# A change to a kernel

A Trainium2 kernel in Tile. Each change is traced through the code before it is run; then its result is given, and at the end why.

## The inputs

The reference program's inputs, by name, type and shape:

~~~text
L0_attn_a_x: float32 [16, 512, 256]
L0_attn_a_Wq: float32 [256, 256]
L0_attn_a_bq: float32 [256]
L0_attn_a_Wk: float32 [256, 256]
L0_attn_a_bk: float32 [256]
L0_attn_a_Wv: float32 [256, 256]
L0_attn_a_bv: float32 [256]
L0_attn_a_Wo: float32 [256, 256]
L0_attn_a_bo: float32 [256]
L0_attn_b_Wqkv: float32 [256, 768]
L0_attn_b_Wout: float32 [256, 256]
L0_attn_b_bout: float32 [256]
L0_ffn_w_gate: int32 [768, 256]
L0_ffn_w_up: int32 [768, 256]
L0_ffn_w_down: int32 [256, 768]
~~~

## The kernel

This version passes the check below.

~~~python
from contextlib import ExitStack
import concourse.bass as bass
import concourse.tile as tile
from concourse import mybir
from concourse.masks import make_identity
from concourse._compat import with_exitstack
F32 = mybir.dt.float32
I32 = mybir.dt.int32
AF = mybir.ActivationFunctionType
ALU = mybir.AluOpType
AX = mybir.AxisListType
PSUM = bass.MemoryType.PSUM
P = 128
S = 512
D = 256
H = 16
DH = 16
FF = 768
NT = S // P
NC = D // P
NF = FF // P
HALF = 32
NG = 4
WIN = P + 2 * HALF
W = NG + WIN
KC = W // 2
STARTS = [min(max(P * t - HALF, 0), S - WIN) for t in range(NT)]
SCALE = 0.25
DEQUANT = 1.0 / 127.0
EPS = 1e-5
MASKED = -1.0e30
C_PAR = 0
C_HEAD = C_PAR + 2
C_PERM = C_HEAD + 8
C_COS = C_PERM + P
C_SIN = C_COS + S
C_MASK = C_SIN + S
C_ALL = C_MASK + NT * W
G_MASK = 0
G_DIAG = G_MASK + NT * W
G_SEL = G_DIAG + D
G_ALL = G_SEL + NG
U = 64
NU = S // U
KP = HALF + S + HALF
SCORES = "scores"
SCORES_SLOT = 2.6
B_SLOTS = 89.0
A_WORK = 50.0
F_WORK = 31.0
SWAP = [i ^ 1 for i in range(32)]
@with_exitstack
def kernel_body(
    ctx: ExitStack,
    tc: tile.TileContext,
    x: bass.AP,
    wq: bass.AP,
    wk: bass.AP,
    wv: bass.AP,
    wo: bass.AP,
    bqk: bass.AP,
    bv: bass.AP,
    bo: bass.AP,
    wqkv: bass.AP,
    wout: bass.AP,
    bout: bass.AP,
    w_gate: bass.AP,
    w_up: bass.AP,
    w_down: bass.AP,
    c_all: bass.AP,
    c_glob: bass.AP,
    c_spread: bass.AP,
    out: bass.AP,
):
    nc = tc.nc
    B = x.shape[0]
    const = ctx.enter_context(tc.tile_pool(name="const", bufs=1))
    xpool = ctx.enter_context(tc.tile_pool(name="xpool", bufs=4))
    w1 = ctx.enter_context(tc.tile_pool(name="w1", bufs=1))
    w2 = ctx.enter_context(tc.tile_pool(name="w2", bufs=2))
    w3 = ctx.enter_context(tc.tile_pool(name="w3", bufs=3))
    ps_s = ctx.enter_context(tc.tile_pool(name="ps_s", bufs=1, space=PSUM))
    ps_y = ctx.enter_context(tc.tile_pool(name="ps_y", bufs=1, space=PSUM))
    ps_u = ctx.enter_context(tc.tile_pool(name="ps_u", bufs=3, space=PSUM))
    def load_x(b):
        t = xpool.tile([P, NT, D], F32, tag="x", name=f"x_{b}")
        nc.sync.dma_start(t, x[b].rearrange("(t p) d -> p t d", p=P))
        return t
    x_next = load_x(0)
    ident = const.tile([P, P], F32, tag="ident", name="ident")
    make_identity(nc, ident)
    masks = const.tile([P, C_PERM], F32, tag="masks", name="masks")
    nc.scalar.dma_start(masks, c_all[:, 0:C_PERM])
    perm = w1.tile([P, P], F32, tag="db", name="perm")
    nc.scalar.dma_start(perm, c_all[:, C_PERM : C_PERM + P])
    cos = const.tile([P, S], F32, tag="cos", name="cos")
    nc.scalar.dma_start(cos, c_all[:, C_COS : C_COS + S])
    sins = const.tile([P, S], F32, tag="sins", name="sins")
    nc.scalar.dma_start(sins, c_all[:, C_SIN : C_SIN + S])
    cglob = const.tile([H * NG, G_ALL - G_DIAG], F32, tag="cglob", name="cglob")
    nc.scalar.dma_start(cglob, c_glob[:, G_DIAG:G_ALL])
    par_mask = masks[:, C_PAR : C_PAR + 2]
    head_mask = masks[:, C_HEAD : C_HEAD + 8]
    g_diag = cglob[:, 0:D]
    g_sel = cglob[:, D : D + NG]
    def load_w(ap, name, n=NC):
        t = const.tile([P, n, ap.shape[1]], F32, tag=name, name=name)
        nc.sync.dma_start(t, ap.rearrange("(c p) e -> p c e", p=P))
        return t
    wq_sb = load_w(wq, "wq_sb")
    wk_sb = load_w(wk, "wk_sb")
    wv_sb = load_w(wv, "wv_sb")
    wo_sb = load_w(wo, "wo_sb")
    bqk_sb = const.tile([P, 2, NC], F32, tag="bqk_sb", name="bqk_sb")
    nc.scalar.dma_start(bqk_sb, bqk)
    bv_sb = const.tile([P, NC], F32, tag="bv_sb", name="bv_sb")
    nc.scalar.dma_start(bv_sb, bv.rearrange("(c p) -> p c", p=P))
    bias_sb = {}
    for name, ap in (("bo", bo), ("bout", bout)):
        t = const.tile([P, D], F32, tag=name, name=name)
        nc.scalar.dma_start(t, ap.partition_broadcast(P))
        bias_sb[name] = t
    sign = const.tile([P, 1], F32, tag="sign", name="sign")
    nc.vector.tensor_reduce(sign, perm, AX.X, ALU.add, negate=True)
    nc.vector.tensor_scalar(sins, sins, sign, None, ALU.mult)
    mask3 = const.tile([P, 3, P], F32, tag="mask3", name="mask3")
    nc.gpsimd.memset(mask3, 0.0)
    for i in range(2):
        rows = mask3[U * i : U * i + U]
        for low in (True, False):
            nc.gpsimd.affine_select(
                out=rows,
                in_=rows,
                pattern=[[0, 3], [1 if low else -1, P]],
                compare_op=ALU.is_ge,
                fill=MASKED,
                base=0 if low else 2 * HALF,
                channel_multiplier=-1 if low else 1,
            )
    nc.gpsimd.memset(mask3[0:U, 0, 0 : HALF + NG], MASKED)
    nc.gpsimd.memset(mask3[U:P, 2, P - HALF : P], MASKED)
    def dequant(ap, name, n, by):
        raw = w1.tile([P, n, ap.shape[1]], I32, tag="ht", name=f"raw_{name}")
        nc.sync.dma_start(raw, ap.rearrange("(c p) e -> p c e", p=P))
        t = const.tile([P, n, ap.shape[1]], F32, tag=name, name=name)
        nc.vector.tensor_scalar(t, raw, by, None, ALU.mult)
        return t
    wg_sb = dequant(w_gate, "wg_sb", NC, DEQUANT)
    wu_sb = dequant(w_up, "wu_sb", NC, DEQUANT)
    wd_sb = dequant(w_down, "wd_sb", NF, 0.5 * DEQUANT)
    wqkv_sb = load_w(wqkv, "wqkv_sb")
    wout_sb = load_w(wout, "wout_sb")
    neg_half = const.tile([P, NT], F32, tag="neg_half", name="neg_half")
    nc.gpsimd.memset(neg_half, -0.5)
    va = const.tile([P, NT, H // 2, 3, DH], F32, tag="va", name="va")
    vb = const.tile([P, NT, H // 2, 3, DH], F32, tag="vb", name="vb")
    vw = [const.tile([P, NT, H // 2, 3, DH], F32, tag=f"vw{i}", name=f"vw{i}") for i in range(2)]
    kp = const.tile([P, NC, KP], F32, tag="kp", name="kp")
    for t in (va, vb, *vw, kp):
        nc.gpsimd.memset(t, 0.0)
    ps = ps_u.tile([P, S], F32, tag="u", name="ps_bo")
    for kc in range(NC):
        nc.tensor.matmul(
            ps[:, :D],
            bv_sb[:, kc : kc + 1].to_broadcast([P, P]),
            wo_sb[:, kc, :],
            start=(kc == 0),
            stop=(kc == NC - 1),
        )
    nc.vector.tensor_tensor(bias_sb["bo"], bias_sb["bo"], ps[:, :D], ALU.add)
    def normalize(xt, tag):
        stats = w2.tile([P, NT, 6], F32, tag="stats", name=f"stats_{tag}")
        mv = w2.tile([P, NT, 2], F32, tag="mv", name=f"mv_{tag}")
        for t in range(NT):
            nc.vector.bn_stats(stats[:, t, :], xt[:, t, :])
            nc.vector.bn_aggr(mv[:, t, :], stats[:, t, :])
        rstd = w2.tile([P, NT], F32, tag="rstd", name=f"rstd_{tag}")
        nc.gpsimd.tensor_scalar(rstd, mv[:, :, 1], EPS, None, ALU.add)
        nc.gpsimd.tensor_tensor(rstd, rstd, neg_half, ALU.pow)
        xn = w1.tile([P, NT, D], F32, tag="xn", name=f"xn_{tag}")
        for t in range(NT):
            nc.vector.tensor_scalar(
                xn[:, t, :],
                xt[:, t, :],
                mv[:, t, 0:1],
                rstd[:, t : t + 1],
                ALU.subtract,
                ALU.mult,
            )
        return xn
    def turned(xn, tag):
        xnt = w2.tile([P, NC, S], F32, tag="xnt", name=f"xnt_{tag}")
        for c in range(NC):
            ps = ps_u.tile([P, S], F32, tag="u", name=f"lt_{tag}_{c}")
            for t in range(NT):
                nc.tensor.transpose(
                    ps[:, t * P : (t + 1) * P], xn[:, t, c * P : (c + 1) * P], ident
                )
            if c == 0:
                nc.vector.tensor_copy(xnt[:, c, :], ps)
            else:
                nc.scalar.copy(xnt[:, c, :], ps)
        return xnt
    def add_bias(xt, name):
        nc.gpsimd.tensor_tensor(
            xt, xt, bias_sb[name].unsqueeze(1).to_broadcast([P, NT, D]), ALU.add
        )
    def project_out(xt, t, y_of, w_sb, n, tag):
        po = ps_u.tile([P, S], F32, tag="u", name=f"po_{tag}_{t}")
        for c in range(n):
            nc.tensor.matmul(
                po[:, :D], y_of(c), w_sb[:, c, :], start=(c == 0), stop=(c == n - 1)
            )
        nc.vector.tensor_tensor(xt[:, t, :], xt[:, t, :], po[:, :D], ALU.add)
    def values(dst, xnt, w_sb, lo, tag):
        for t in range(NT):
            ps = ps_u.tile([P, S], F32, tag="u", name=f"psv_{tag}_{t}")
            for kc in range(NC):
                nc.tensor.matmul(
                    ps[:, :D],
                    xnt[:, kc, t * P : (t + 1) * P],
                    w_sb[:, kc, lo : lo + D],
                    start=(kc == 0),
                    stop=(kc == NC - 1),
                )
            src = ps[:, :D].rearrange("p (g two d) -> p g two d", two=2, d=DH)
            if t % 2:
                nc.vector.tensor_copy(dst[:, t, :, 0::2, :], src)
            else:
                nc.scalar.copy(dst[:, t, :, 0::2, :], src)
            yield 0.9
    def channels(xnt, w_sb, lo, tag):
        ps = ps_u.tile([P, S], F32, tag="u", name=f"psc_{tag}")
        for kc in range(NC):
            nc.tensor.matmul(
                ps, w_sb[:, kc, lo : lo + P], xnt[:, kc, :], start=(kc == 0), stop=(kc == NC - 1)
            )
        return ps
    def by_channel(rden, n, pool, tag, name):
        rdc = pool.tile([P, n, H, DH], F32, tag=tag, name=name)
        nc.gpsimd.tensor_copy(rdc, rden.unsqueeze(3).to_broadcast([P, n, H, DH]))
        return rdc.rearrange("p n h d -> p n (h d)")
    def split_heads(dst, src, oc):
        for par in range(2):
            nc.vector.tensor_scalar(
                dst[:, par, oc, :], src, par_mask[:, par : par + 1], None, ALU.mult
            )
    def window_attention(b, xt, xnt):
        add_bias(xt, "bo")
        q = [w3.tile([P, S], F32, tag="tmp", name=f"q_{b}_{oc}") for oc in range(NC)]
        qp = w1.tile([P, 2, NC, S], F32, tag="qa", name=f"qa_{b}")
        for oc in range(NC):
            ps = channels(xnt, wk_sb, oc * P, f"ka{b}_{oc}")
            nc.scalar.activation(
                kp[:, oc, HALF : HALF + S], ps, AF.Identity, bias=bqk_sb[:, 1, oc : oc + 1]
            )
            ps = channels(xnt, wq_sb, oc * P, f"qa{b}_{oc}")
            nc.scalar.activation(q[oc], ps, AF.Identity, bias=bqk_sb[:, 0, oc : oc + 1])
            split_heads(qp, q[oc], oc)
            yield 3.6
        yield from values(va, xnt, wv_sb, 0, f"a{b}")
        nc.sync.dma_start(vw[0][HALF:P], va[0 : P - HALF])
        nc.sync.dma_start(vw[0][0:HALF, 1:NT], va[P - HALF : P, 0 : NT - 1])
        nc.sync.dma_start(vw[1][0 : P - HALF], va[HALF:P])
        nc.sync.dma_start(vw[1][P - HALF : P, 0 : NT - 1], va[0:HALF, 1:NT])
        kg = w1.tile([P, NC, 8, NG], F32, tag="kg", name=f"kg_{b}")
        for oc in range(NC):
            nc.gpsimd.tensor_tensor(
                kg[:, oc],
                kp[:, oc, HALF : HALF + NG].unsqueeze(1).to_broadcast([P, 8, NG]),
                head_mask.unsqueeze(2).to_broadcast([P, 8, NG]),
                ALU.mult,
            )
        sgp = ps_u.tile([P, NT, H * NG], F32, tag="u", name=f"sgp_{b}")
        for t in range(NT):
            for oc in range(NC):
                nc.tensor.matmul(
                    sgp[:, t, oc * 32 : oc * 32 + 32],
                    q[oc][:, t * P : (t + 1) * P],
                    kg[:, oc],
                    start=True,
                    stop=True,
                )
        sg = w1.tile([P, NT, 4, NC, 2 * NG], F32, tag="sg", name=f"sg_{b}")
        for oc in range(NC):
            nc.vector.tensor_copy(
                sg[:, :, :, oc, :],
                sgp[:, :, oc * 32 : oc * 32 + 32].rearrange("p t (j m) -> p t j m", j=4),
            )
        xg = w1.tile([P, NC, H, NG], F32, tag="xg", name=f"xg_{b}")
        nc.gpsimd.tensor_copy(xg, xnt[:, :, 0:NG].unsqueeze(2).to_broadcast([P, NC, H, NG]))
        vg_ps = ps_u.tile([P, S], F32, tag="u", name=f"vgp_{b}")
        for kc in range(NC):
            nc.tensor.matmul(
                vg_ps[: H * NG, :D],
                xg[:, kc],
                wv_sb[:, kc, :],
                start=(kc == 0),
                stop=(kc == NC - 1),
            )
        vg = w1.tile([H * NG, D], F32, tag="vg", name=f"vg_{b}")
        nc.vector.tensor_tensor(vg, vg_ps[: H * NG, :D], g_diag, ALU.mult)
        glob = global_queries(b, q)
        next(glob)
        yield 3.0
        def scores(t):
            mask = mask3[:, 0 if t == 0 else 2 if t == NT - 1 else 1, :]
            sc = w2.tile([P, 4, NC, 2, P + NG], F32, tag="sc", name=f"sc_{b}_{t}")
            flat = sc.rearrange("p j c two w -> p (j c two) w")
            small = w2.tile([P, 2, H], F32, tag="small", name=f"sm_{b}_{t}")
            rden = w2.tile([P, 1, H], F32, tag="rden_a", name=f"rda_{b}_{t}")
            kept[t] = sc, rden
            nc.vector.tensor_copy(
                flat[:, :, P:], sg[:, t].rearrange("p j c (two n) -> p (j c two) n", two=2)
            )
            ps = ps_s.tile([P, 4, NC, 2, P], F32, tag="s", name=f"sa_{b}_{t}")
            for oc in range(NC):
                for par in range(2):
                    for half in range(2):
                        for j in range(4):
                            rows = slice(32 * j, 32 * j + 32)
                            u = 2 * t + half
                            nc.tensor.matmul(
                                ps[U * half : U * half + U, j, oc, par, :],
                                qp[rows, par, oc, u * U : (u + 1) * U],
                                kp[rows, oc, u * U : u * U + P],
                                start=True,
                                stop=True,
                            )
            nc.vector.tensor_tensor(
                flat[:, :, 0:P],
                ps.rearrange("p j c two w -> p (j c two) w"),
                mask.unsqueeze(1).to_broadcast([P, H, P]),
                ALU.add,
            )
            for hs in (slice(0, H // 2), slice(H // 2, H)):
                part = flat[:, hs, :]
                nc.vector.tensor_reduce(small[:, 0, hs], part, AX.X, ALU.max, negate=True)
                nc.gpsimd.tensor_tensor(
                    part,
                    part,
                    small[:, 0, hs].unsqueeze(2).to_broadcast([P, H // 2, P + NG]),
                    ALU.add,
                )
                nc.scalar.activation(part, part, AF.Exp, scale=SCALE)
                nc.vector.tensor_reduce(small[:, 1, hs], part, AX.X, ALU.add)
            nc.vector.reciprocal(
                rden[:, 0, :].rearrange("p (c j two) -> p j c two", c=NC, j=4),
                small[:, 1, :].rearrange("p (j c two) -> p j c two", c=NC, j=4),
            )
        def weighted(t, at_last=None):
            sc, rden = kept.pop(t)
            pg_ps = ps_u.tile([P, S], F32, tag="u", name=f"pgp_{b}_{t}")
            pq = w2.tile([P, H * NG], F32, tag="pq", name=f"pq_{b}_{t}")
            for oc in range(NC):
                nc.gpsimd.tensor_copy(
                    pq[:, oc * 32 : oc * 32 + 32].rearrange("p (j two n) -> p j two n", j=4, n=NG),
                    sc[:, :, oc, :, P:],
                )
            nc.tensor.transpose(pg_ps[: H * NG, :P], pq, ident)
            rdc = by_channel(rden, 1, w1, "rdc", f"rdca_{b}_{t}")
            for oc in range(NC):
                nc.tensor.transpose(
                    pg_ps[:, (1 + oc) * P : (2 + oc) * P],
                    rdc[:, 0, oc * P : (oc + 1) * P],
                    ident,
                )
            pg = w2.tile([P, 1 + NC, P], F32, tag="pg", name=f"pgs_{b}_{t}")
            nc.vector.tensor_copy(pg[: H * NG, 0, :], pg_ps[: H * NG, :P])
            nc.scalar.copy(pg[:, 1:, :], pg_ps[:, P : 3 * P])
            db = pg[:, 1:, :]
            parts = [(oc, par) for oc in range(NC) for par in range(2)]
            pts = []
            def turn(oc, par):
                ps = ps_u.tile([P, 4, P], F32, tag="u", name=f"tp_{b}_{t}_{oc}_{par}")
                for j in range(4):
                    nc.tensor.transpose(ps[:, j, :], sc[:, j, oc, par, 0:P], ident)
                pt = w3.tile([P, 4, P], F32, tag="pt", name=f"pt_{b}_{t}_{oc}_{par}")
                if par:
                    nc.vector.tensor_copy(pt, ps)
                else:
                    nc.scalar.copy(pt, ps)
                pts.append(pt)
            turn(*parts[0])
            yield 1.2
            y_ps = ps_u.tile([P, NC, P], F32, tag="u", name=f"ya_{b}_{t}")
            for n, (oc, par) in enumerate(parts):
                if n == 0:
                    for c in range(NC):
                        nc.tensor.matmul(
                            y_ps[:, c, :],
                            vg[:, c * P : (c + 1) * P],
                            pg[: H * NG, 0, :],
                            start=(c == 0),
                            stop=False,
                            skip_group_check=True,
                        )
                for half in range(2):
                    for j in range(4):
                        nc.tensor.matmul(
                            y_ps[32 * j : 32 * j + 32, oc, U * half : U * half + U],
                            vw[half][:, t, 4 * oc + j, par : par + 2, :],
                            pts[n][:, j, U * half : U * half + U],
                            start=False,
                            stop=True,
                            skip_group_check=True,
                        )
                if n + 1 < len(parts):
                    turn(*parts[n + 1])
                if n == 2 and at_last:
                    at_last()
                if n + 1 < len(parts):
                    yield 1.4
            yt = w2.tile([P, NC, P], F32, tag="yta", name=f"yt_{b}_{t}")
            nc.vector.tensor_tensor(yt, y_ps, db, ALU.mult)
            if t == 0:
                nc.scalar.copy(yt[:, :, 0:NG], kept["glob"])
            kept[t] = yt
        def finish(t):
            yt = kept.pop(t)
            project_out(xt, t, lambda c: yt[:, c, :], wo_sb, NC, f"a{b}")
            yield 0.9
        kept = {}
        yield SCORES
        scores(0)
        yield 0.0
        next(glob)
        yield 0.5
        next(glob)
        yield 2.0
        for t in range(NT):
            if t + 1 < NT:
                yield SCORES
                scores(t + 1)
                yield 0.0
            yield from weighted(t, (lambda: kept.update(glob=next(glob))) if t == 0 else None)
            yield 1.4
            if t:
                yield from finish(t - 1)
        yield from finish(NT - 1)
    def global_queries(b, q):
        R = H * NG
        qg = w1.tile([P, NC, 8, NG], F32, tag="qg", name=f"qg_{b}")
        ps = ps_u.tile([P, S], F32, tag="u", name=f"gq_{b}")
        for oc in range(NC):
            nc.gpsimd.tensor_tensor(
                qg[:, oc],
                q[oc][:, 0:NG].unsqueeze(1).to_broadcast([P, 8, NG]),
                head_mask.unsqueeze(2).to_broadcast([P, 8, NG]),
                ALU.mult,
            )
            nc.tensor.matmul(
                ps[32 * oc : 32 * oc + 32, :],
                qg[:, oc],
                kp[:, oc, HALF : HALF + S],
                start=True,
                stop=True,
            )
        gp = w3.tile([R, S], F32, tag="tmp", name=f"gp_{b}")
        small = w1.tile([R, 4], F32, tag="gsmall", name=f"gsm_{b}")
        nc.vector.tensor_reduce(small[:, 0:1], ps[:R, :], AX.X, ALU.max)
        nc.vector.tensor_scalar(small[:, 1:2], small[:, 0:1], -SCALE, None, ALU.mult)
        nc.scalar.activation(
            gp, ps[:R, :], AF.Exp, bias=small[:, 1:2], scale=SCALE, accum_out=small[:, 2:3]
        )
        nc.vector.reciprocal(small[:, 3:4], small[:, 2:3])
        yield
        tp = ps_u.tile([P, NT, R], F32, tag="u", name=f"tg_{b}")
        for c in range(NT):
            nc.tensor.transpose(tp[:, c, :], gp[:, c * P : (c + 1) * P], ident[:R, :R])
        pg = w1.tile([P, NT, R], F32, tag="pgq", name=f"pgq_{b}")
        nc.scalar.copy(pg, tp)
        yield
        og = ps_u.tile([P, S], F32, tag="u", name=f"og_{b}")
        for c in range(NT):
            nc.tensor.matmul(
                og[:R, :D],
                pg[:, c, :],
                va[:, c, :, 0::2, :],
                start=(c == 0),
                stop=(c == NT - 1),
            )
        om = w1.tile([R, D], F32, tag="om", name=f"om_{b}")
        nc.vector.scalar_tensor_tensor(
            om, og[:R, :D], small[:, 3:4], g_diag, ALU.mult, ALU.mult
        )
        yield
        yp = ps_u.tile([P, NC, NG], F32, tag="u", name=f"yg_{b}")
        for oc in range(NC):
            nc.tensor.matmul(
                yp[:, oc, :], om[:, oc * P : (oc + 1) * P], g_sel, start=True, stop=True
            )
        yg = w1.tile([P, NC, NG], F32, tag="yg", name=f"ygs_{b}")
        nc.vector.tensor_copy(yg, yp)
        yield yg
    def feed_forward(b, xt, xnt, tag, between=lambda f: None):
        ht = w1.tile([P, NF, S], F32, tag="ht", name=f"ht_{tag}{b}")
        for f in range(NF):
            gate = channels(xnt, wg_sb, f * P, f"g{tag}{b}_{f}")
            th = w3.tile([P, S], F32, tag="tmp", name=f"th_{tag}{b}_{f}")
            nc.scalar.activation(th, gate, AF.Tanh, scale=0.5)
            nc.vector.scalar_tensor_tensor(th, th, 1.0, gate, ALU.add, ALU.mult)
            yield 1.7
            up = channels(xnt, wu_sb, f * P, f"u{tag}{b}_{f}")
            nc.vector.tensor_tensor(ht[:, f, :], th, up, ALU.mult)
            between(f)
            yield 1.7
        for t in range(NT):
            project_out(
                xt, t, lambda c: ht[:, c, t * P : (t + 1) * P], wd_sb, NF, f"{tag}{b}"
            )
            yield 2.6
    def rotary_attention(b, xt, xnt):
        add_bias(xt, "bout")
        yield 2.0
        yield from values(vb, xnt, wqkv_sb, 2 * D, f"b{b}")
        def rotated(dst, src, t1):
            nc.vector.stream_shuffle(t1, src, SWAP)
            nc.gpsimd.tensor_tensor(dst, src, cos, ALU.mult)
            nc.vector.tensor_tensor(t1, t1, sins, ALU.mult)
            nc.vector.tensor_tensor(dst, dst, t1, ALU.add)
        qp = w1.tile([P, 2, NC, S], F32, tag="qb", name=f"qb_{b}")
        qr = w1.tile([P, 2, NC, S], F32, tag="qr", name=f"qr_{b}")
        kt = w1.tile([P, NC, S], F32, tag="kt", name=f"kt_{b}")
        kr = w1.tile([P, NC, S], F32, tag="kr", name=f"kr_{b}")
        for oc in range(NC):
            tmp = w2.tile([P, 4, S], F32, tag="ptb", name=f"tmpb_{b}_{oc}")
            qt, qrt = tmp[:, 0, :], tmp[:, 1, :]
            ps = channels(xnt, wqkv_sb, oc * P, f"qb{b}_{oc}")
            nc.scalar.copy(qt, ps)
            split_heads(qp, qt, oc)
            rotated(qrt, qt, tmp[:, 2, :])
            split_heads(qr, qrt, oc)
            yield 1.5
            ps = channels(xnt, wqkv_sb, D + oc * P, f"kb{b}_{oc}")
            nc.scalar.copy(kt[:, oc, :], ps)
            rotated(kr[:, oc, :], kt[:, oc, :], tmp[:, 3, :])
            yield 1.5
        den = w1.tile([P, NT, H], F32, tag="den", name=f"den_{b}")
        for oc in range(NC):
            for par in range(2):
                for t in range(NT):
                    ps = ps_s.tile([P, 4, S], F32, tag="s", name=f"dn_{b}_{oc}_{par}_{t}")
                    for j in range(4):
                        rows = slice(32 * j, 32 * j + 32)
                        nc.tensor.matmul(
                            ps[:, j, :],
                            qp[rows, par, oc, t * P : (t + 1) * P],
                            kt[rows, oc, :],
                            start=True,
                            stop=True,
                        )
                    for j in range(4):
                        h = 8 * oc + 2 * j + par
                        nc.scalar.activation(
                            ps[:, j, :],
                            ps[:, j, :],
                            AF.Exp,
                            scale=SCALE,
                            accum_out=den[:, t, h : h + 1],
                        )
                    yield 3.2
        rden = w1.tile([P, NT, H], F32, tag="rden", name=f"rden_{b}")
        nc.vector.reciprocal(rden, den)
        db = w1.tile([P, NC, S], F32, tag="db", name=f"db_{b}")
        rdc = by_channel(rden, NT, w2, "ptb", f"rdcb_{b}")
        def turn_den(oc):
            bp = ps_u.tile([P, S], F32, tag="u", name=f"dbp_{b}_{oc}")
            for t in range(NT):
                nc.tensor.transpose(
                    bp[:, t * P : (t + 1) * P], rdc[:, t, oc * P : (oc + 1) * P], ident
                )
            nc.scalar.copy(db[:, oc, :], bp)
        yt = db
        strips = [slice(32 * j, 32 * j + 32) for j in range(4)]
        y_of = {}
        def numerators(oc, segments):
            tag = f"{b}_{oc}_{segments[0][0]}_{segments[0][1]}"
            ps = ps_s.tile([P, 4, S], F32, tag="s", name=f"nm_{tag}")
            for c, par, at in segments:
                n = S - c * P
                for j, rows in enumerate(strips):
                    nc.tensor.matmul(
                        ps[:, j, at : at + n],
                        kr[rows, oc, c * P : (c + 1) * P],
                        qr[rows, par, oc, c * P :],
                        start=True,
                        stop=True,
                    )
            pt = w2.tile([P, 4, S], F32, tag="ptb", name=f"ptb_{tag}")
            nc.scalar.activation(pt, ps, AF.Exp, scale=SCALE)
            for _, _, at in segments:
                nc.gpsimd.affine_select(
                    out=pt[:, :, at : at + P],
                    in_=pt[:, :, at : at + P],
                    pattern=[[0, 4], [1, P]],
                    compare_op=ALU.is_ge,
                    fill=0.0,
                    base=0,
                    channel_multiplier=-1,
                )
            return pt
        def products(oc, segments, pt):
            if oc not in y_of:
                y_of[oc] = ps_y.tile([P, S], F32, tag="y", name=f"yb_{b}_{oc}"), set()
            y_ps, seen = y_of[oc]
            for c, par, at in segments:
                n = S - c * P
                seen.add((c, par))
                for j, rows in enumerate(strips):
                    nc.tensor.matmul(
                        y_ps[rows, c * P :],
                        vb[:, c, 4 * oc + j, par : par + 2, :],
                        pt[:, j, at : at + n],
                        start=len(seen) == 1,
                        stop=len(seen) == 2 * NT,
                    )
            if len(seen) == 2 * NT:
                nc.vector.tensor_tensor(yt[:, oc, :], y_ps, db[:, oc, :], ALU.mult)
        fits = [[(0, 0, 0)], [(0, 1, 0)]]
        fits += [[(1, par, 0), (3, par, S - P)] for par in range(2)]
        fits += [[(2, 0, 0), (2, 1, S // 2)]]
        groups = [(oc, segments) for oc in range(NC) for segments in fits]
        pts = []
        for i, g in enumerate(groups):
            if i == 1:
                turn_den(0)
                turn_den(1)
            pts.append(numerators(*g))
            if i:
                products(*groups[i - 1], pts[i - 1])
            yield 2.0
        products(*groups[-1], pts[-1])
        yield 1.5
        for t in range(NT):
            project_out(
                xt, t, lambda c: yt[:, c, t * P : (t + 1) * P], wout_sb, NC, f"b{b}"
            )
            yield 1.0
    def chain(*parts):
        for p in parts:
            yield from p
    def store(b):
        nc.sync.dma_start(out[b].rearrange("(t p) d -> p t d", p=P), xs[b])
        yield 0.0
    def alone(work):
        for _ in work:
            pass
    def side_by_side(lead, lead_len, *streams):
        total = lead_len + NT * SCORES_SLOT * (len(streams) > 1)
        streams = [[0.0, *s, None] for s in streams]
        at = 0.0
        while True:
            waiting = [s for s in streams if s[3] == SCORES and s[0] <= at / total]
            if waiting:
                s = waiting[0]
                s[3] = None
                next(s[1])
                at += SCORES_SLOT
            else:
                step = next(lead, None)
                if step is None:
                    break
                at += step
            for s in streams:
                while s[0] < at / total and s[3] != SCORES:
                    step = next(s[1], None)
                    if step is None:
                        s[0] = 9.0
                    elif step == SCORES:
                        s[3] = SCORES
                    else:
                        s[0] += step / s[2]
        for s in streams:
            alone(s[1])
    xs = {0: x_next, 1: load_x(1)}
    xn = {}
    xnt = {}
    def norm(stage, b):
        xn[stage] = normalize(xs[b], f"{stage}{b}")
    def turn(stage, b):
        xnt[stage] = turned(xn[stage], f"{stage}{b}")
    def local(b, wait=0.0, rest=0.0):
        yield wait
        norm("a", b)
        yield 4.0
        turn("a", b)
        yield from window_attention(b, xs[b], xnt["a"])
        norm("f", b)
        yield 4.0
        turn("f", b)
        yield rest
    def rotary(b):
        turn("b", b)
        yield from rotary_attention(b, xs[b], xnt["b"])
    def feeds(b):
        if b + 1 < B:
            yield from feed_forward(b + 1, xs[b + 1], xnt["f"], "f")
        if b:
            norm("h", b - 1)
            yield 3.0
            turn("h", b - 1)
            yield from feed_forward(b - 1, xs[b - 1], xnt["h"], "h")
            yield from store(b - 1)
    with tc.manual_schedule(engines={mybir.EngineType.PE}):
        alone(local(0))
        side_by_side(
            feed_forward(0, xs[0], xnt["f"], "f"), F_WORK, (local(1), A_WORK)
        )
        for b in range(B):
            norm("b", b)
            if b + 2 < B:
                xs[b + 2] = load_x(b + 2)
            streams = []
            if b + 2 < B:
                wait, rest = 0.14 * A_WORK, 0.04 * A_WORK
                streams.append((local(b + 2, wait, rest), A_WORK + wait + rest))
            streams.append((feeds(b), F_WORK * ((b + 1 < B) + (b > 0)) + 3.0 * (b > 0)))
            side_by_side(rotary(b), B_SLOTS, *streams)
        norm("h", B - 1)
        turn("h", B - 1)
        alone(chain(feed_forward(B - 1, xs[B - 1], xnt["h"], "h"), store(B - 1)))
def _constants():
    import numpy as np
    p = np.arange(P)
    c_all = np.zeros((P, C_ALL), np.float32)
    for par in range(2):
        c_all[:, C_PAR + par] = (p // DH) % 2 == par
    for h in range(P // DH):
        c_all[:, C_HEAD + h] = p // DH == h
    even = p[p % 2 == 0]
    c_all[even + 1, C_PERM + even] = -1.0
    c_all[even, C_PERM + even + 1] = 1.0
    i = ((p % DH) // 2).astype(np.float32)
    theta = np.power(np.float32(10000.0), np.float32(-2.0) * (i - np.float32(1.0)) / np.float32(DH))
    ang = np.arange(S, dtype=np.float32)[None, :] * theta.astype(np.float32)[:, None]
    c_all[:, C_COS : C_COS + S] = np.cos(ang)
    c_all[:, C_SIN : C_SIN + S] = np.sin(ang)
    c_glob = np.zeros((H * NG, G_ALL), np.float32)
    seen = 0
    for t in range(NT):
        key = STARTS[t] + np.arange(WIN)
        query = P * t + p
        window = np.abs(query[:, None] - key[None, :]) <= HALF
        first = np.broadcast_to(t > 0, (P, NG))
        ok = np.concatenate([first, window | (key < NG)[None, :]], axis=1)
        at = C_MASK + t * W
        c_all[:, at : at + W] = np.where(ok, 0.0, MASKED)
        new = np.concatenate([np.zeros(NG, bool), key >= seen])
        c_glob[:, G_MASK + t * W : G_MASK + (t + 1) * W] = np.where(new, 0.0, MASKED)
        seen = STARTS[t] + WIN
    r = np.arange(H * NG)
    c_glob[:, G_DIAG : G_DIAG + D] = (np.arange(D) // DH)[None, :] == (r // NG)[:, None]
    c_glob[:, G_SEL : G_SEL + NG] = np.arange(NG)[None, :] == (r % NG)[:, None]
    c_spread = (np.arange(D) // DH)[None, :] == np.arange(H)[:, None]
    return c_all, c_glob, c_spread.astype(np.float32)
def kernel(**inputs):
    import numpy as np
    import concourse.bacc as bacc
    from concourse.bass_utils import run_bass_kernel_spmd
    a = {k.removeprefix("L0_"): np.asarray(v) for k, v in inputs.items()}
    c_all, c_glob, c_spread = _constants()
    cols = lambda v: v.reshape(NC, P).T
    sent = {
        "x": a["attn_a_x"],
        "wq": a["attn_a_Wq"].T,
        "wk": a["attn_a_Wk"].T,
        "wv": a["attn_a_Wv"].T,
        "wo": a["attn_a_Wo"].T,
        "bqk": np.stack([cols(a["attn_a_bq"]), cols(a["attn_a_bk"])], axis=1),
        "bv": a["attn_a_bv"],
        "bo": a["attn_a_bo"],
        "wqkv": a["attn_b_Wqkv"],
        "wout": a["attn_b_Wout"],
        "bout": a["attn_b_bout"],
        "w_gate": a["ffn_w_gate"].T,
        "w_up": a["ffn_w_up"].T,
        "w_down": a["ffn_w_down"].T,
        "c_all": c_all,
        "c_glob": c_glob,
        "c_spread": c_spread,
    }
    nc = bacc.Bacc("TRN2", target_bir_lowering=False, num_devices=1)
    arrays, args = {}, []
    for name, v in sent.items():
        v = np.ascontiguousarray(v)
        arrays[f"in_{name}_dram"] = v
        args.append(
            nc.dram_tensor(
                f"in_{name}_dram", v.shape, mybir.dt.from_np(v.dtype), kind="ExternalInput"
            ).ap()
        )
    args.append(
        nc.dram_tensor("out_0_dram", sent["x"].shape, F32, kind="ExternalOutput").ap()
    )
    with tile.TileContext(nc) as tc:
        kernel_body(tc, *args)
    r = run_bass_kernel_spmd(nc, [arrays], core_ids=[0])
    return r.results[0]["out_0_dram"]
~~~

## The check

Each version is built for the chip and then run in the instruction-level simulator with its race detector on. The run must end, and the outputs must be finite and agree with the reference within bounds. A version can fail by a data race, a semaphore race, a deadlock, NaN or inf, wrong values, a read of memory that it has not written, or a refusal by the build. The simulator fills memory that was never written with NaN and refuses most reads of bytes that still belong to an earlier tile. Tile gives a tile its slot at its first write; tiles of one tag take their slots in the order in which the code first writes them, while other ready work may be reordered; a deadlock over slots is found when the kernel is built. The race detector takes semaphore waits and drains, with what follows from them, as order. Queue order serves between TensorE's matmuls and transposes, except in the row-tile case below; on another engine it does not order a compute instruction's write after an earlier compute instruction's read, whatever the distance. It also counts as data races, when nothing orders them, two engines on one PSUM bank and 32-partition quadrant, reads included; two matmuls from different row tiles of one tiling mode into one bank and quadrant; and two Pool instructions in which different Q7 cores both read or both write the same 16 partitions, the cores being counted from each operand's start partition. A wait on an engine's compute instruction covers its earlier compute instructions. Most reads of SBUF or PSUM bytes last written under another tensor's name are refused, padding included.

## Change 1, to the kernel above

~~~diff
--- before.py
+++ after.py
@@ -44,10 +44,10 @@
 NU = S // U
 KP = HALF + S + HALF
 SCORES = "scores"
-SCORES_SLOT = 2.6
-B_SLOTS = 89.0
-A_WORK = 50.0
-F_WORK = 31.0
+SCORES_SLOT = 2.8
+B_SLOTS = 94.0
+A_WORK = 48.0
+F_WORK = 32.4
 SWAP = [i ^ 1 for i in range(32)]
 @with_exitstack
 def kernel_body(
@@ -257,7 +257,7 @@
             ps = channels(xnt, wq_sb, oc * P, f"qa{b}_{oc}")
             nc.scalar.activation(q[oc], ps, AF.Identity, bias=bqk_sb[:, 0, oc : oc + 1])
             split_heads(qp, q[oc], oc)
-            yield 3.6
+            yield 3.5
         yield from values(va, xnt, wv_sb, 0, f"a{b}")
         nc.sync.dma_start(vw[0][HALF:P], va[0 : P - HALF])
         nc.sync.dma_start(vw[0][0:HALF, 1:NT], va[P - HALF : P, 0 : NT - 1])
@@ -302,7 +302,7 @@
         nc.vector.tensor_tensor(vg, vg_ps[: H * NG, :D], g_diag, ALU.mult)
         glob = global_queries(b, q)
         next(glob)
-        yield 3.0
+        yield 4.0
         def scores(t):
             mask = mask3[:, 0 if t == 0 else 2 if t == NT - 1 else 1, :]
             sc = w2.tile([P, 4, NC, 2, P + NG], F32, tag="sc", name=f"sc_{b}_{t}")
@@ -382,7 +382,7 @@
                     nc.scalar.copy(pt, ps)
                 pts.append(pt)
             turn(*parts[0])
-            yield 1.2
+            yield 0.9
             y_ps = ps_u.tile([P, NC, P], F32, tag="u", name=f"ya_{b}_{t}")
             for n, (oc, par) in enumerate(parts):
                 if n == 0:
@@ -410,7 +410,7 @@
                 if n == 2 and at_last:
                     at_last()
                 if n + 1 < len(parts):
-                    yield 1.4
+                    yield 1.6 if n == 0 else 1.3
             yt = w2.tile([P, NC, P], F32, tag="yta", name=f"yt_{b}_{t}")
             nc.vector.tensor_tensor(yt, y_ps, db, ALU.mult)
             if t == 0:
@@ -427,14 +427,14 @@
         next(glob)
         yield 0.5
         next(glob)
-        yield 2.0
+        yield 3.7
         for t in range(NT):
             if t + 1 < NT:
                 yield SCORES
                 scores(t + 1)
                 yield 0.0
             yield from weighted(t, (lambda: kept.update(glob=next(glob))) if t == 0 else None)
-            yield 1.4
+            yield 0.8
             if t:
                 yield from finish(t - 1)
         yield from finish(NT - 1)
@@ -500,11 +500,11 @@
             th = w3.tile([P, S], F32, tag="tmp", name=f"th_{tag}{b}_{f}")
             nc.scalar.activation(th, gate, AF.Tanh, scale=0.5)
             nc.vector.scalar_tensor_tensor(th, th, 1.0, gate, ALU.add, ALU.mult)
-            yield 1.7
+            yield 1.75
             up = channels(xnt, wu_sb, f * P, f"u{tag}{b}_{f}")
             nc.vector.tensor_tensor(ht[:, f, :], th, up, ALU.mult)
             between(f)
-            yield 1.7
+            yield 1.75
         for t in range(NT):
             project_out(
                 xt, t, lambda c: ht[:, c, t * P : (t + 1) * P], wd_sb, NF, f"{tag}{b}"
@@ -559,7 +559,7 @@
                             scale=SCALE,
                             accum_out=den[:, t, h : h + 1],
                         )
-                    yield 3.2
+                    yield 3.4
         rden = w1.tile([P, NT, H], F32, tag="rden", name=f"rden_{b}")
         nc.vector.reciprocal(rden, den)
         db = w1.tile([P, NC, S], F32, tag="db", name=f"db_{b}")
@@ -629,7 +629,7 @@
             pts.append(numerators(*g))
             if i:
                 products(*groups[i - 1], pts[i - 1])
-            yield 2.0
+            yield 2.2
         products(*groups[-1], pts[-1])
         yield 1.5
         for t in range(NT):
@@ -647,49 +647,57 @@
         for _ in work:
             pass
     def side_by_side(lead, lead_len, *streams):
+        work = sum(s[1] for s in streams)
+        streams = [[s[2], (s[3] - s[2]) / s[1], s[0], None, s[2]] for s in streams]
         total = lead_len + NT * SCORES_SLOT * (len(streams) > 1)
-        streams = [[0.0, *s, None] for s in streams]
-        at = 0.0
+        per_slot = work / total
+        at, budget = 0.0, 0.0
         while True:
             waiting = [s for s in streams if s[3] == SCORES and s[0] <= at / total]
             if waiting:
-                s = waiting[0]
-                s[3] = None
-                next(s[1])
-                at += SCORES_SLOT
+                waiting[0][3] = None
+                next(waiting[0][2])
+                step = SCORES_SLOT
             else:
                 step = next(lead, None)
                 if step is None:
                     break
-                at += step
-            for s in streams:
-                while s[0] < at / total and s[3] != SCORES:
-                    step = next(s[1], None)
-                    if step is None:
-                        s[0] = 9.0
-                    elif step == SCORES:
-                        s[3] = SCORES
-                    else:
-                        s[0] += step / s[2]
+            at += step
+            budget += step * per_slot
+            while budget > 0.0:
+                now = at / total
+                able = [s for s in streams if s[3] is None and s[4] <= now and s[0] <= now + 0.1]
+                if not able:
+                    break
+                s = min(able, key=lambda s: s[0])
+                step = next(s[2], None)
+                if step is None:
+                    streams.remove(s)
+                elif step == SCORES:
+                    s[3] = SCORES
+                else:
+                    s[0] += step * s[1]
+                    budget -= step
         for s in streams:
-            alone(s[1])
+            alone(s[2])
     xs = {0: x_next, 1: load_x(1)}
     xn = {}
     xnt = {}
     def norm(stage, b):
-        xn[stage] = normalize(xs[b], f"{stage}{b}")
+        for waiting in list(xn):
+            turn(*waiting)
+        xn[stage, b] = normalize(xs[b], f"{stage}{b}")
     def turn(stage, b):
-        xnt[stage] = turned(xn[stage], f"{stage}{b}")
-    def local(b, wait=0.0, rest=0.0):
-        yield wait
+        if (stage, b) in xn:
+            xnt[stage] = turned(xn.pop((stage, b)), f"{stage}{b}")
+    def local(b):
         norm("a", b)
-        yield 4.0
+        yield 1.0
         turn("a", b)
         yield from window_attention(b, xs[b], xnt["a"])
         norm("f", b)
-        yield 4.0
+        yield 1.0
         turn("f", b)
-        yield rest
     def rotary(b):
         turn("b", b)
         yield from rotary_attention(b, xs[b], xnt["b"])
@@ -698,14 +706,14 @@
             yield from feed_forward(b + 1, xs[b + 1], xnt["f"], "f")
         if b:
             norm("h", b - 1)
-            yield 3.0
+            yield 1.0
             turn("h", b - 1)
             yield from feed_forward(b - 1, xs[b - 1], xnt["h"], "h")
             yield from store(b - 1)
     with tc.manual_schedule(engines={mybir.EngineType.PE}):
         alone(local(0))
         side_by_side(
-            feed_forward(0, xs[0], xnt["f"], "f"), F_WORK, (local(1), A_WORK)
+            feed_forward(0, xs[0], xnt["f"], "f"), F_WORK, (local(1), A_WORK, 0.0, 1.0)
         )
         for b in range(B):
             norm("b", b)
@@ -713,9 +721,8 @@
                 xs[b + 2] = load_x(b + 2)
             streams = []
             if b + 2 < B:
-                wait, rest = 0.14 * A_WORK, 0.04 * A_WORK
-                streams.append((local(b + 2, wait, rest), A_WORK + wait + rest))
-            streams.append((feeds(b), F_WORK * ((b + 1 < B) + (b > 0)) + 3.0 * (b > 0)))
+                streams.append((local(b + 2), A_WORK, 0.13, 0.95))
+            streams.append((feeds(b), F_WORK * ((b + 1 < B) + (b > 0)), 0.0, 1.0))
             side_by_side(rotary(b), B_SLOTS, *streams)
         norm("h", B - 1)
         turn("h", B - 1)
~~~

### Trace

1. Hunks in order.
 - Constants: `SCORES_SLOT`, `B_SLOTS`, `A_WORK`, `F_WORK` become 2.8, 94, 48, 32.4. They act only through `side_by_side`.
 - Yields in `window_attention` (3.5, 4.0, 0.9, 1.6/1.3, 3.7, 0.8), `feed_forward` (1.75), and `rotary_attention` (3.4, 2.2): interleaving weights only.
 - `side_by_side`: new stream records, a shared budget, start fractions, `streams.remove`.
 - `norm`/`turn`: `xn` keyed by (stage, b), pending turns flushed. Tags `xn` (1 slot), `xnt` (2 slots) and `u` (3 banks) are touched.
 - `local`, `feeds`: shorter yields, no wait/rest. Call sites pass (gen, work, start, end).
 No tile shape, operand, engine or access pattern is altered; what changes is program order, which TensorE keeps under `manual_schedule`.

2. Does the Python of `side_by_side` hold? The record is [pos, rate, gen, flag, start]. For `(local(1), A_WORK, 0.0, 1.0)` it is [0.0, 1/48, gen, None, 0.0]. `work` is taken before `streams` is rebuilt. `next(waiting[0][2])` resumes after `yield SCORES`, runs `scores(t)`, and meets `yield 0.0`, so no StopIteration arises there. A 0.0 step leaves the budget unchanged, but each generator has few of those, so the loop ends. A finished stream is removed and `able` is rebuilt. An empty list breaks out. The string step is caught by `elif step == SCORES`. Remaining streams are drained by `alone(s[2])`. `yield 1.6 if n == 0 else 1.3` parses as one expression.

3. Do the work sums agree with the constants? Local: 1.0 + 7.0 + 3.6 + 4.0 + 0.5 + 3.7 + 4·(0.9+1.6+1.3+1.3+0.8 = 5.9) + 4·0.9 + 1.0 = 48.0. Feed: 12·1.75 + 4·2.6 + 1.0 = 32.4. Lead: 2 + 3.6 + 6 + 16·3.4 + 10·2.2 + 1.5 + 4 = 93.5 against 94. An inexact sum would alter pacing only.

4. Can `xn`, with one slot, be asked for twice? Suppose `local(b+2)` has run `norm("f", b+2)` and yielded, then `feeds(b)` reaches `norm("h", b-1)`. Without help the second tile would wait for transposes standing later on TensorE. `for waiting in list(xn): turn(*waiting)` emits those transposes before the new `normalize`. The later `turn("f", b+2)` finds the key popped and does nothing, with `xnt["f"]` already set. The opposite case, h pending and local's norm arriving, closes the same way.

5. Can `xnt`, with two slots, hold three live tiles? At the start of iteration b, f(b+1) is live and the first lead step turns b(b). The third request is a(b+2), gated by `s[4] <= now` with start 0.13. Total is 94 + 4·2.8 = 105.2, so the gate is at 13.68. Lead positions: 2.0, then 2.9, 3.8, 4.7, 5.6 after `values`, then 7.1, 8.6, 10.1, 11.6 after the last `channels(xnt, wqkv_sb, D + oc * P, ...)`. At 11.6 the ratio is 0.110, closed. The next lead step, the first `dn`, gives 15.0, ratio 0.143, open. Every read of b(b) is already emitted, so a(b+2) takes that slot.
 Later h(b-1) comes only after `yield from feed_forward(b + 1, ...)`, so f(b+1)'s slot is free. f(b+2) comes after every read of a(b+2), the last being `xg`/`values`. Two are live at most. The drain at the end of `side_by_side` finishes h(b-1) before the next b tile.
 For the preliminary call: f(0), a(1), then f(1) in a(1)'s slot.
 For b = B-2 and B-1, no local runs: f then h, or h beside b.

6. Could a stream take the wrong dictionary entry? `feeds(b)` reads `xnt["f"]` at its first advance. After the first lead step (now = 0.019), only feeds is able, local being gated. `feed_forward` then keeps the tile as an argument. The preliminary lead evaluated `xnt["f"]` before local(1) started. `xnt["a"]`, `xnt["h"]`, `xnt["b"]` are each read straight after the corresponding `turn`.

7. Do PSUM slots stay acyclic under any interleaving? `ps_s` has one 4-bank slot: `dn`, `nm` and `sa` tiles each have all writes and reads emitted between two yields, so none is held across a switch. In `ps_u`, the gate, up, psc, psv, po, tp, lt tiles are likewise closed within a step. Only `y_ps` in `weighted` spans yields. That leaves two of three banks cycling, also when a flushed `turned` is emitted. `ps_y` belongs to rotary alone. Totals stay 4+1+3 = 8 banks.

8. Tag `tmp` in `w3`, three slots: q0, q1 from local, one `th` from the single running feed, and `gp`. q0 and q1 plus `th` make three. `gp` is first written after the last q reads (`sgp`, `qg`) are emitted, so it takes a q slot whose readers stand earlier. A second `th` follows the `ht` multiply of the first. `sc` and `yta` hold two each, `pt` at most two of three, all inside the single local stream. `ht` belongs to one feed at a time. `ptb`, `db`, `qb` are rotary's.

9. Persistent tiles and x: `kp`, `va`, `vw` are written by one local at a time; `vb` by one rotary. x tiles b-1, b, b+1, b+2 fill four slots, and `store(b-2)` was emitted in iteration b-1. `norm("b", b)` follows the drained f feed of b. `norm("h", b-1)` follows the drained rotary(b-1). `kept["glob"]` still arrives at n == 2 of t = 0, before `yt[:, :, 0:NG]`.

10. Races: could a new neighbour bring two row tiles to one bank and quadrant? In `scores`, `dn` and `nm`, row tile j writes bank j of the same 4-bank slot, and an ACT or DVE reader of each tile stands between successive users. The other u matmuls use full K, or, for `gq` and `y_ps`, all 128 rows with differing column strips. Accumulation in `y_ps` starts with `start=(c == 0)` over its bank, and an interleaved matmul from another stream goes to a different bank because `y_ps` stays live. The Trainium skill's PSUM page says `first_mm` clears only the bank that it writes, so the partial sums survive. Pool instructions keep their start partitions. Cross-engine waits follow the tile accesses.

11. Weighing: no fault found. The riskiest new access is the earlier a(b+2) write into `xnt` beside a pending `xn`. It is closed by the 0.13 start, against 11.6/105.2 for the last reader of b(b), and by the flush in `norm`. The remaining risk is a slot cycle in the builder that the count missed. The forecast is a pass.

Verdict before the run: it passes the check (chance of passing: 88 in 100).

### Result

The version passed the check.

## Why change 1 passed

A near version deadlocked:

~~~text
DeadlockException: Deadlock detected!
Tile x_4_4181 (needed by I-4182, InstDMACopy from kernel.py::87) is waiting for a slot of tag 'x' of pool 'xpool' (bufs=4); all of that tag's slots are held by x_0_79, x_1_163, x_2_1622, x_3_2839.
Tile xnt_a2_1714 (needed by I-1726, InstTensorCopy from kernel.py::202) is waiting for a slot of tag 'xnt' of pool 'w2' (bufs=2); all of that tag's slots are held by xnt_b0_1624, xnt_f1_1567.
If the tiles on a line above must be live at the same time, raise bufs= for their tag or give some of them another tag.
  line 799, in kernel: with tile.TileContext(nc) as tc:
~~~

From that version to this one:

~~~diff
--- before.py
+++ after.py
@@ -649,5 +649,5 @@
     def side_by_side(lead, lead_len, *streams):
         work = sum(s[1] for s in streams)
-        streams = [[s[2], (s[3] - s[2]) / s[1], s[0], None] for s in streams]
+        streams = [[s[2], (s[3] - s[2]) / s[1], s[0], None, s[2]] for s in streams]
         total = lead_len + NT * SCORES_SLOT * (len(streams) > 1)
         per_slot = work / total
@@ -666,5 +666,6 @@
             budget += step * per_slot
             while budget > 0.0:
-                able = [s for s in streams if s[3] is None and s[0] <= at / total + 0.1]
+                now = at / total
+                able = [s for s in streams if s[3] is None and s[4] <= now and s[0] <= now + 0.1]
                 if not able:
                     break
@@ -684,7 +685,10 @@
     xnt = {}
     def norm(stage, b):
-        xn[stage] = normalize(xs[b], f"{stage}{b}")
+        for waiting in list(xn):
+            turn(*waiting)
+        xn[stage, b] = normalize(xs[b], f"{stage}{b}")
     def turn(stage, b):
-        xnt[stage] = turned(xn[stage], f"{stage}{b}")
+        if (stage, b) in xn:
+            xnt[stage] = turned(xn.pop((stage, b)), f"{stage}{b}")
     def local(b):
         norm("a", b)
@@ -718,5 +722,5 @@
             streams = []
             if b + 2 < B:
-                streams.append((local(b + 2), A_WORK, 0.12, 0.95))
+                streams.append((local(b + 2), A_WORK, 0.13, 0.95))
             streams.append((feeds(b), F_WORK * ((b + 1 < B) + (b > 0)), 0.0, 1.0))
             side_by_side(rotary(b), B_SLOTS, *streams)
~~~

`xnt` has two slots. While `rotary(b)` still reads b's tile and the f feed holds the other, `turn("a", b + 2)` must not be emitted.

The line that keeps this is `s[4] <= now`. Total is 94 + 4·2.8 = 105.2, so a start of 0.13 opens at 13.68. The last `channels` reads of b's tile are out by lead position 11.6 (0.110), and the next position is 15.0.

The near version had only `s[0] <= at / total + 0.1`. With start 0.12, that test first holds at 2.9. By hand count, the feed's smaller position delays local's `norm` to 7.1 and its `turn` to 8.6 (not run). The oc = 1 `channels` of rotary, still reading `xnt_b0`, come later in TensorE's fixed order. The message fits this: `xnt_a2` waits while `xnt_b0` and `xnt_f1` hold both slots. The wait for `x_4` is likely a consequence, since `x_0` is stored later.

By count, the gate decides the case: even 0.12 would open at 12.62. The message does not exercise the flush in `norm`. The slot rule comes from the message and the stated Tile behaviour, the positions from the code.

On a chip. No chip run of this version is shown, and a pass in the simulator leaves that open.

The trace in hindsight. The forecast was right. Step 5 decided it: 11.6 against 13.68 recounts correctly, and it names the slot conflict in which the near version deadlocked. Step 3's sums of 48.0, 32.4 and 93.5 also hold.

Step 10 is false in "The other u matmuls use full K, or, for `gq` and `y_ps`, all 128 rows": the first `y_ps` matmuls contract `vg` and `pg[: H * NG, 0, :]` over H·NG = 64 rows, and those with `om` and the transposes of `gp` also use 64. These lines are unchanged.

The run settles step 11's doubt about a missed slot cycle. Whether the pending-`xn` flush of step 4 was needed remains not run.

To carry over. When a change to generator pacing lets a stream start ahead of the lead, compute the lead position of its first write to a shared tag, lookahead included, and compare it with the last emitted read of the tile whose slot it needs.
